# Masked multi-head attention, stacked graph-attention layers and final layer norm

A Trainium2 kernel in raw Bass, and a series of changes to it. Each change is traced through the code, then its result is given.

The kernel runs three stages, each a block of per-engine programs ordered by counting semaphores. The attention stage and the graph-attention and feed-forward stage handle groups of four graphs in alternating even and odd buffers. Results go through the DRAM arrays `hist` and `mask_hist`, and the final stage adds two `hist` entries and normalizes the sum. The tensor engine multiplies high and low float32r parts into the banks of `ps`. The scalar engine evaluates exponentials and GELU, the vector engine evaluates scores, residuals and statistics, and Pool finishes the layer norms.

## The inputs

The reference program's inputs, by name, type and shape:

~~~text
x: float32 [64, 128, 256]
adj: int32 [64, 128, 128]
L0_gnn_Wq: float32 [256, 256]
L0_gnn_Wk: float32 [256, 256]
L0_gnn_Wv: float32 [256, 256]
L0_gnn_Wo: float32 [256, 256]
L1_gnn_attn_w: float32 [3, 512]
L1_gnn_attn_b: float32 [3]
L1_gnn_W1: float32 [3, 256, 1024]
L1_gnn_b1: float32 [3, 1024]
L1_gnn_W2: float32 [3, 1024, 256]
L1_gnn_b2: float32 [3, 256]
L1_gnn_g1: float32 [3, 256]
L1_gnn_beta1: float32 [3, 256]
L1_gnn_g2: float32 [3, 256]
L1_gnn_beta2: float32 [3, 256]
~~~

## The kernel

This version passes the check below. Parts that the changes do not touch are left out, as marked.

~~~python
from contextlib import ExitStack
import concourse.bass as bass
from concourse import mybir
F32 = mybir.dt.float32
F32R = mybir.dt.float32r
I32 = mybir.dt.int32
ALU = mybir.AluOpType
ACT = mybir.ActivationFunctionType
AX = mybir.AxisListType
P = 128
GROUP = 4
EPS = 1e-5
MASKED = -1e30
LOWEST = -3.0e38
def split_product(pe, out, w, x, w_of, x_of):
    terms = [(a, b, k) for k in range(2) for a, b in ((0, 0), (0, 1), (1, 0))]
    for n, (a, b, k) in enumerate(terms):
        last = pe.matmul(out, w_of(w[a], k), x_of(x[b], k), start=(n == 0), stop=(n == len(terms) - 1))
    return last
def gnn_kernel(nc, x_in, adj, Wq, Wk, Wv, Wo, attn_w, attn_b, W1, b1, W2, b2, g1, beta1, g2, beta2, out):
    B, N, D = x_in.shape
    L, F = b1.shape
    NH = 8
    DK = D // NH
    KT = D // P
    FT = F // P
    NG = B // GROUP
    TOK = GROUP * N
    T = L * NG
    SCALE = 1.0 / float(DK) ** 0.5
    assert N == P and KT == 2 and TOK == 512 and FT == 8 and NG % 2 == 0
    hist = nc.dram_tensor("hist", [T + NG, GROUP, N, D], F32).ap()
    mask_hist = nc.dram_tensor("mask_hist", [NG, GROUP, N, N], F32).ap()
    x_g = x_in.rearrange("(t j) p d -> t j p d", j=GROUP)
    adj_g = adj.rearrange("(t j) p m -> t j p m", j=GROUP)
    out_g = out.rearrange("(t j) p d -> t j p d", j=GROUP)
    def layer_of(t):
        l = t >> (NG.bit_length() - 1)
        return l if isinstance(l, int) else nc.s_assert_within(
            l, 0, L - 1, skip_runtime_bounds_check_because="t is a step, below L * NG")
    def block_of(dram, t):
        return dram[bass.ds(t, 1)].rearrange("o j p d -> p (o j) d")
    with ExitStack() as whole:
        def tensor_maker(ctx, stage=""):
            return lambda name, shape, dt=F32: ctx.enter_context(nc.sbuf_tensor(stage + name, shape, dt))
        def sem_maker(ctx):
            return lambda *names: [ctx.enter_context(nc.semaphore(n)) for n in names]
        sb, sems = tensor_maker(whole), sem_maker(whole)
        ps = whole.enter_context(nc.psum_tensor("ps", [P, 8, 512], F32))
        ident = sb("ident", [P, P])
        b1_cols = sb("b1_cols", [P, L, FT])
        affine = sb("affine", [P, L, 5, D])
        b2_rows = sb("b2_rows", [P, L, D])
        half_neg = sb("half_neg", [P, GROUP])
        w1_raw = sb("w1_raw", [P, KT, F])
        w2_raw = sb("w2_raw", [P, FT, D])
        ident_set, const_ld, w_ld, aff_set = sems("ident_set", "const_ld", "w_ld", "aff_set")
        stored = sems("stored_even", "stored_odd")
        def load_layer_weights(e, layer):
            e.dma_start(w1_raw[:], W1[bass.ds(layer, 1)].rearrange("o (k p) f -> p (o k) f", p=P)).then_inc(w_ld, 16)
            e.dma_start(w2_raw[:], W2[bass.ds(layer, 1)].rearrange("o (m p) d -> p (o m) d", p=P)).then_inc(w_ld, 16)
        fence_dve = sb("fence_dve", [P, 64])
        holds = {"dve": 0, "pool": 0}
        fence_pool = sb("fence_pool", [P, 64])
        def hold_dve(e, sem, value):
            e.wait_ge(sem, value)
            n = holds["dve"] = holds["dve"] + 1
            e.memset(fence_dve[:, n:n + 1], 0.0)
        def hold_pool(e, sem, value):
            e.wait_ge(sem, value)
            n = holds["pool"] = holds["pool"] + 1
            e.tensor_tensor(fence_pool[:, n:n + 1], half_neg[:, 0:1], half_neg[:, 0:1], ALU.add)
        def layernorm_on_pool(e, chain, n0, stats, inv, y, dest, done=None):
            e.tensor_scalar(inv[:, 0, :], stats[:, :, 1], EPS, None, ALU.add).then_inc(chain, 1)
            e.tensor_scalar(inv[:, 1, :], stats[:, :, 0], -1.0, None, ALU.mult).then_inc(chain, 1)
            e.wait_ge(chain, n0 + 1)
            e.tensor_tensor(inv[:, 2, :], inv[:, 0, :], half_neg[:], ALU.pow).then_inc(chain, 1)
            e.wait_ge(chain, n0 + 3)
            e.tensor_tensor(inv[:, 3, :], inv[:, 1, :], inv[:, 2, :], ALU.mult).then_inc(chain, 1)
            hold_pool(e, chain, n0 + 4)
            for j in range(GROUP):
                last = e.tensor_scalar(dest[:, j, :], y[:, j, 0:D], inv[:, 2, j:j + 1], inv[:, 3, j:j + 1],
                                       ALU.mult, ALU.add)
            last.then_inc(chain if done is None else done, 1)
        with ExitStack() as ctx:
            sb = tensor_maker(ctx, "att_")
# ... lines 87 to 96 left out
            VW = DK + 2
# ... lines 98 to 120 left out
            S = ps[:, 0:4, 0:2 * N]
            A = [ps[:, 4, :], ps[:, 5, :]]
            PB = [ps[:, 6, :], ps[:, 7, :]]
            def steps(e, body, tail=1):
                with e.Fori(0, NG // 2 - 1) as q:
                    for par in range(2):
                        body(q, par, True)
                body(NG // 2 - 1, 0, True)
                body(NG // 2 - 1, 1, False)
            block = ctx.enter_context(nc.Block())
            @block.sync
            def _(e):
                def load(t, par):
                    e.dma_start(xl[par][:], block_of(x_g, t)).then_inc(x_ld[par], 16)
                    e.dma_start(adjl[par][:], block_of(adj_g, t)).then_inc(x_ld[par], 16)
                for n, w in enumerate((Wq, Wk, Wv, Wo)):
                    e.dma_start(w_raw[:, n], w.rearrange("(k p) n -> p k n", p=P)).then_inc(wa_ld, 16)
                load(0, 0)
                load(1, 1)
                load_layer_weights(e, 0)
                def body(q, par, more):
                    t = 2 * q + par
                    e.wait_ge(masks_made, 2 * (t + 1))
                    e.dma_start(block_of(mask_hist, t), mask1[par][:]).then_inc(mask1_st[par], 16)
                    if more:
                        e.wait_ge(y_out, GROUP * (t + 1))
                        load(t + 2, par)
                    e.wait_ge(ln_out, t + 1)
                    e.dma_start(block_of(hist, t), xo[par][:]).then_inc(stored[par], 16)
                with e.Fori(0, NG // 2 - 1) as q:
                    for par in range(2):
                        body(q, par, True)
                body(NG // 2 - 1, 0, False)
                body(NG // 2 - 1, 1, False)
                for par in range(2):
                    e.wait_ge(mask1_st[par], 16 * (NG // 2))
                    e.wait_ge(stored[par], 16 * (NG // 2))
            @block.gpsimd
            def _(e):
                e.memset(ident[:], 0.0).then_inc(eye_made, 1)
                e.wait_ge(eye_made, 1)
                e.affine_select(out=ident[:], in_=ident[:], compare_op=ALU.not_equal, fill=1.0, base=0,
                                pattern=[[-1, P]], channel_multiplier=1).then_inc(ident_set, 1)
                e.memset(half_neg[:], -0.5).then_inc(eye_made, 1)
                for par in range(2):
                    e.memset(v[par][:], 1.0).then_inc(v_set, 1)
                e.wait_ge(const_ld, 16 * 6 * L)
                e.tensor_tensor(affine[:, :, 2, :], affine[:, :, 1, :], b2_rows[:], ALU.add).then_inc(aff_set, 1)
                e.wait_ge(eye_made, 2)
                def body(q, par, more):
                    t = 2 * q + par
                    e.wait_ge(stored[par], 16 * q)
                    hold_pool(e, mv_out, t + 1)
                    layernorm_on_pool(e, ln_chain, 4 * t, mv[par], inv, y[par], xo[par], ln_out)
                    e.wait_ge(ln_out, t + 1)
                steps(e, body)
            @block.tensor
            def _(e):
                e.wait_ge(ident_set, 1)
                e.wait_ge(wa_split, 2)
                def transposes(q1, par):
                    e.wait_ge(x_ld[par], 32 * (q1 + 1))
                    for k in range(KT):
                        for j in range(GROUP):
                            mm = e.transpose(A[k][:, j * N:(j + 1) * N], xl[par][:, j, k * P:(k + 1) * P], ident[:])
                        mm.then_inc(xT_made, 1)
                def project(t1, par, n):
# ... lines 188 to 193 left out
                    if n < 4:
                        mm = split_product(e, bank, (w_hi, w_lo), xT,
                                           lambda w, k: w[:, n // 2, k, (n % 2) * P:(n % 2 + 1) * P],
                                           lambda x, k: x[:, k, :])
                    else:
                        for h in range(2):
                            j = 2 * (n - 4) + h
                            mm = split_product(e, bank[:, h * D:(h + 1) * D], xT, (w_hi, w_lo),
                                               lambda x, k: x[:, k, j * N:(j + 1) * N],
                                               lambda w, k: w[:, 2, k, :])
                    mm.then_inc(proj_made, 1)
                def scores(par, j):
# ... lines 206 to 210 left out
                    mm.then_inc(s_made, 1)
                def body(q, par, more):
                    t = 2 * q + par
                    for j in range(GROUP):
# ... lines 215 to 255 left out
                        split_product(e, PB[0][:, 0:D], attT, (w_hi, w_lo), lambda x, k: x[:, k, :],
                                      lambda w, k: w[:, 3, k, :]).then_inc(wo_made, 1)
                transposes(0, 0)
                for n in range(4):
# ... lines 260 to 266 left out
            def _(e):
                with nc.allow_non_contiguous_dma(reason="columns of b1, once"):
                    for l in range(L):
                        e.dma_start(b1_cols[:, l, :], b1[l].rearrange("(m p) -> p m", p=P)).then_inc(const_ld, 16)
                for l in range(L):
                    for n, c in ((0, g1), (1, beta1), (3, g2), (4, beta2)):
                        e.dma_start(affine[:, l, n, :], c[l:l + 1, :].to_broadcast([P, D])).then_inc(const_ld, 16)
                    e.dma_start(b2_rows[:, l, :], b2[l:l + 1, :].to_broadcast([P, D])).then_inc(const_ld, 16)
                def xT_hi(t1):
                    for k in range(KT):
                        e.wait_ge(xT_made, 2 * t1 + k + 1)
                        e.copy(xT[0][:, k, :], A[k]).then_inc(xT_hi_out, 1)
                def proj_copy(t1, par, n):
                    e.wait_ge(proj_made, 6 * t1 + n + 1)
                    if n < 4:
                        e.copy(qk[par][:, n, :], A[n % 2]).then_inc(proj_out, 1)
                    else:
                        for h in range(2):
                            ins = e.copy(v[par][:, 2 * (n - 4) + h, :, 0:DK],
                                         A[n % 2][:, h * D:(h + 1) * D].rearrange("p (h d) -> p h d", d=DK))
                        ins.then_inc(proj_out, 1)
                def exps(i, half):
                    for h in range(4 - 4 * half, 8 - 4 * half):
                        ins = e.activation(probs[:, h, :], probs[:, h, :], ACT.Exp, bias=neg_peak[:, h:h + 1], scale=SCALE)
                    ins.then_inc(exped, 1)
                def body(q, par, more):
                    t = 2 * q + par
                    for j in range(GROUP):
                        i = GROUP * t + j
                        e.wait_ge(pT_made, 2 * i + 1)
                        e.copy(probsT[:, 4:8, :].rearrange("p h n -> p (h n)"), PB[1]).then_inc(pT_out_b, 1)
                        if more and j == 1:
                            xT_hi(t + 1)
                        if more and j == 2:
                            proj_copy(t + 1, 1 - par, 0)
                            proj_copy(t + 1, 1 - par, 1)
                        if more and j == 3:
                            proj_copy(t + 1, 1 - par, 4)
                        if more or j < GROUP - 1:
                            e.wait_ge(peaked, i + 2)
                            exps(i + 1, 0)
                        e.wait_ge(attT_made, i + 1)
                        e.copy(attT[0][:].rearrange("p k n -> p (k n)"), PB[1][:, 0:D]).then_inc(attT_hi_out, 1)
                        if more or j < GROUP - 1:
                            exps(i + 1, 1)
                        if more and j == 2:
                            proj_copy(t + 1, 1 - par, 2)
                            proj_copy(t + 1, 1 - par, 3)
                        if more and j == 3:
                            proj_copy(t + 1, 1 - par, 5)
                xT_hi(0)
                for n in range(4):
                    proj_copy(0, 0, n)
                e.wait_ge(v_set, 2)
                e.wait_ge(peaked, 1)
                exps(0, 0)
                exps(0, 1)
                proj_copy(0, 0, 4)
                proj_copy(0, 0, 5)
                steps(e, body)
            @block.vector
            def _(e):
# ... lines 329 to 333 left out
                def make_masks(q1, par, t1, first=False):
                    e.wait_ge(x_ld[par], 32 * (q1 + 1))
                    e.tensor_scalar(mask[par][:], adjl[par][:], 0.0, MASKED, ALU.is_equal, ALU.mult).then_inc(masks_made, 1)
                    for j in range(GROUP):
                        ins = e.tensor_tensor(eye_sum[:, j, :], adjl[par][:, j, :], ident[:], ALU.add)
                    ins.then_inc(eye_added, 1)
                    e.wait_ge(eye_added, t1 + 1)
                    if not first:
                        e.wait_ge(mask1_st[par], 16 * q1)
                    e.tensor_scalar(mask1[par][:], eye_sum[:], 0.0, MASKED, ALU.is_le, ALU.mult).then_inc(masks_made, 1)
                def xT_lo(t1):
                    for k in range(KT):
                        e.wait_ge(xT_hi_out, 2 * t1 + k + 1)
                        e.tensor_tensor(xT[1][:, k, :], A[k], xT[0][:, k, :].bitcast(F32), ALU.subtract).then_inc(xT_lo_out, 1)
                def masked_scores(i, t_, par, j):
                    e.wait_ge(s_made, i + 1)
                    hold_dve(e, masks_made, 2 * t_ + 1)
                    for h in range(NH):
                        r, c = h % 4, h // 4
                        ins = e.tensor_tensor_reduce(out=probs[:, h, :], in0=S[:, r, c * N:(c + 1) * N],
                                                     in1=mask[par][:, j, :], scale=1.0, scalar=LOWEST,
                                                     op0=ALU.add, op1=ALU.max, accum_out=peak[:, h:h + 1])
                    ins.then_inc(scored, 1)
                    e.wait_ge(scored, i + 1)
                    e.tensor_scalar(neg_peak[:], peak[:], -SCALE, None, ALU.mult).then_inc(peaked, 1)
                def body(q, par, more):
                    t = 2 * q + par
                    for j in range(GROUP):
                        i = GROUP * t + j
                        e.wait_ge(pT_made, 2 * i + 2)
                        e.tensor_copy(probsT[:, 0:4, :].rearrange("p h n -> p (h n)"), PB[0]).then_inc(pT_out_a, 1)
                        if more and j == 2:
                            make_masks(q + (par + 1) // 2, 1 - par, t + 1)
                        if more and j == 1:
                            xT_lo(t + 1)
                        if j < GROUP - 1:
                            masked_scores(i + 1, t, par, j + 1)
                        elif more:
                            masked_scores(i + 1, t + 1, 1 - par, 0)
                        e.wait_ge(pv_made, i + 1)
                        pv = PB[0][:, 0:NH * VW].rearrange("p (h w) -> p h w", w=VW)
                        e.reciprocal(rden[:], pv[:, :, DK]).then_inc(den_inv, 1)
                        e.wait_ge(den_inv, i + 1)
                        e.scalar_tensor_tensor(out=att[:].rearrange("p (h d) -> p h d", d=DK), in0=pv[:, :, 0:DK],
                                               scalar=0.0, in1=rden[:].rearrange("p (h o) -> p h o", o=1).to_broadcast([P, NH, DK]),
                                               op0=ALU.max, op1=ALU.mult).then_inc(att_out, 1)
                        e.wait_ge(attT_hi_out, i + 1)
                        e.tensor_tensor(attT[1][:].rearrange("p k n -> p (k n)"), PB[1][:, 0:D],
                                        attT[0][:].rearrange("p k n -> p (k n)").bitcast(F32),
                                        ALU.subtract).then_inc(attT_lo_out, 1)
                        if j == 0:
                            e.wait_ge(ln_out, 2 * q)
                        e.wait_ge(wo_made, i + 1)
                        e.tensor_tensor(y[par][:, j, :], PB[0][:, 0:D], xl[par][:, j, :], ALU.add).then_inc(y_out, 1)
                        e.wait_ge(y_out, i + 1)
                        e.bn_stats(stats[:, j, :], y[par][:, j, :]).then_inc(bn_out, 1)
                    hold_dve(e, bn_out, GROUP * (t + 1))
                    for j in range(GROUP):
                        ins = e.bn_aggr(mv[par][:, j, :], stats[:, j, :])
                    ins.then_inc(mv_out, 1)
                make_masks(0, 0, 0, True)
                xT_lo(0)
                masked_scores(0, 0, 0, 0)
                steps(e, body)
        with ExitStack() as ctx:
            sb = tensor_maker(ctx, "gnn_")
            W = [sb("w1_hi", [P, KT, F], F32R), sb("w1_lo", [P, KT, F], F32R)]
            V = [sb("w2_hi", [P, FT, D], F32R), sb("w2_lo", [P, FT, D], F32R)]
            XW = D + 2
            x = [sb(f"x{i}", [P, GROUP, XW]) for i in range(2)]
            mask = [sb(f"gmask{i}", [P, GROUP, N]) for i in range(2)]
            aw = [sb(f"aw{i}", [P, 2, D]) for i in range(2)]
            ab = [sb(f"ab{i}", [P, 1]) for i in range(2)]
            junk = sb("junk", [P, GROUP, 2, D])
            s_i = sb("s_i", [P, GROUP])
            s_j = sb("s_j", [P, GROUP])
            u = sb("u", [P, GROUP, N])
            top = sb("top", [P, GROUP])
            small = sb("small", [P, 5, GROUP])
            e1 = sb("e1", [P, GROUP, N])
            e2 = sb("e2", [P, GROUP, N])
            pT = sb("pT", [P, GROUP, N])
            rden = sb("grden", [P, GROUP])
            y1 = sb("res1", [P, GROUP, D])
            y2 = sb("res2", [P, GROUP, D])
            norm = sb("norm", [P, GROUP, D])
            h = sb("h", [P, GROUP, D])
            hb = [sb(f"hb{i}", [P, GROUP, D]) for i in range(2)]
            hT = [sb("hT_hi", [P, KT, TOK], F32R), sb("hT_lo", [P, KT, TOK], F32R)]
            g = [sb("g_hi", [P, FT, TOK], F32R), sb("g_lo", [P, FT, TOK], F32R)]
            st1 = sb("st1", [P, GROUP, 6])
            st2 = sb("st2", [P, GROUP, 6])
# ... lines 426 to 429 left out
            g_ld = sems("g_ld_even", "g_ld_odd")
            (w_hi_set, w_split, x_ones, ff1_made, gelu_out, g_lo_out, pT_made, pT_out, agg_made, aij_out, sjT_made,
             u_out, bias_step, bias_out, exp_out, p_out, recip_out, y1_out, bn1_out, mv1_out, ln1, h_out, hb_out,
             hT_made, hT_hi_out, hT_lo_out, ff2_made, y2_out, bn2_out, mv2_out, ln2, norm2_out, x_out) = sems(
                *("g_" + n for n in (
                    "w_hi_set", "w_split", "x_ones", "ff1_made", "gelu_out", "g_lo_out", "pT_made", "pT_out",
                    "agg_made", "aij_out", "sjT_made", "u_out", "bias_step", "bias_out", "exp_out", "p_out",
                    "recip_out", "y1_out", "bn1_out", "mv1_out", "ln1", "h_out", "hb_out", "hT_made", "hT_hi_out",
# ... lines 438 to 440 left out
            AGG = [ps[:, 5, :], ps[:, 6, :]]
            TB = ps[:, 7, :]
            HT = [TB, AGG[0]]
            def steps(e, new_layer, body):
                pairs = NG // 2
                with e.Fori(0, L - 1) as l:
                    new_layer(l, True)
                    with e.Fori(0, pairs) as p:
                        for par in range(2):
                            body(l * pairs + p, par, True, True)
                new_layer(L - 1, False)
                with e.Fori((L - 1) * pairs, L * pairs - 1) as q:
                    for par in range(2):
                        body(q, par, True, True)
                body(L * pairs - 1, 0, True, False)
                body(L * pairs - 1, 1, False, False)
            def ahead(q, par, d):
                return 2 * q + (par + d), (par + d) % 2, q + (par + d) // 2
            block = ctx.enter_context(nc.Block())
            @block.sync
            def _(e):
                def load(t, par, half):
                    e.wait_ge(stored[par], 16 * (half + 1))
                    e.dma_start(x[par][:, :, 0:D], block_of(hist, t)).then_inc(g_ld[par], 16)
                    e.dma_start(mask[par][:], block_of(mask_hist, t & (NG - 1))).then_inc(g_ld[par], 16)
                    l = layer_of(t)
                    e.dma_start(aw[par][:].rearrange("p a d -> p (a d)"),
                                attn_w[bass.ds(l, 1), :].to_broadcast([P, 2 * D])).then_inc(g_ld[par], 16)
                    e.dma_start(ab[par][:], attn_b[bass.ds(l, 1)].rearrange("(a o) -> a o", o=1).to_broadcast([P, 1])).then_inc(g_ld[par], 16)
                def body(q, par, more=True):
                    t = 2 * q + par
                    if more:
                        t1, p1, h1 = ahead(q, par, 1)
                        t3, p3, h3 = ahead(q, par, 3)
                        e.wait_ge(y1_out, GROUP * (t1 + 1))
                        load(t3, p3, h3)
                    e.wait_ge(x_out, t + 1)
                    e.dma_start(block_of(hist, t + NG), xo[par][:]).then_inc(stored[par], 16)
                for t in range(2):
                    load(t, t, 0)
                e.wait_ge(y1_out, GROUP)
                load(2, 0, 1)
                pairs = NG // 2
                with e.Fori(0, L - 1) as l:
                    e.wait_ge(w_split, 2 * (l + 1))
                    load_layer_weights(e, l + 1)
                    with e.Fori(0, pairs) as p:
                        for par in range(2):
                            body(l * pairs + p, par)
                with e.Fori((L - 1) * pairs, L * pairs - 2) as q:
                    for par in range(2):
                        body(q, par)
                body(L * pairs - 2, 0)
                body(L * pairs - 2, 1, False)
                body(L * pairs - 1, 0, False)
                body(L * pairs - 1, 1, False)
                for par in range(2):
                    e.wait_ge(stored[par], 16 * (T + NG) // 2)
            @block.gpsimd
            def _(e):
                for par in range(2):
                    e.memset(x[par][:, :, D:XW], 1.0).then_inc(x_ones, 1)
                e.wait_ge(aff_set, 1)
                def row(l, n):
                    return affine[:, bass.ds(l, 1), n, :].to_broadcast([P, GROUP, D])
                def ln_attention(t1, par1):
                    l = layer_of(t1)
                    hold_pool(e, mv1_out, t1 + 1)
                    layernorm_on_pool(e, ln1, 6 * t1, mv1, inv, y1, norm)
                    e.wait_ge(ln1, 6 * t1 + 5)
                    e.tensor_tensor(norm[:], norm[:], row(l, 0), ALU.mult).then_inc(ln1, 1)
                    e.wait_ge(ln1, 6 * t1 + 6)
                    e.wait_ge(hT_made, 2 * t1)
                    e.tensor_tensor(h[:], norm[:], row(l, 1), ALU.add).then_inc(h_out, 1)
                    e.tensor_tensor(hb[par1][:], norm[:], row(l, 2), ALU.add).then_inc(hb_out, 1)
                    e.wait_ge(hb_out, t1 + 1)
                def ln_ffn(t, par, half):
                    l = layer_of(t)
                    hold_pool(e, mv2_out, t + 1)
                    layernorm_on_pool(e, ln2, 5 * t, mv2, inv, y2, norm, norm2_out)
                    e.wait_ge(norm2_out, t + 1)
                    e.tensor_tensor(norm[:], norm[:], row(l, 3), ALU.mult).then_inc(ln2, 1)
                    e.wait_ge(ln2, 5 * t + 5)
                    e.wait_ge(stored[par], 16 * (half + NG // 2))
                    e.tensor_tensor(xo[par][:], norm[:], row(l, 4), ALU.add).then_inc(x_out, 1)
                    e.wait_ge(x_out, t + 1)
                def body(q, par, a1, a2):
                    if a1:
                        t1, p1, _ = ahead(q, par, 1)
                        ln_attention(t1, p1)
                    ln_ffn(2 * q + par, par, q)
                ln_attention(0, 0)
                steps(e, lambda l, more: None, body)
            @block.tensor
            def _(e):
                def probs_T(t1):
                    e.wait_ge(p_out, t1 + 1)
                    for j in range(GROUP):
                        mm = e.transpose(TB[:, j * N:(j + 1) * N], e1[:, j, :], ident[:])
                    mm.then_inc(pT_made, 1)
# ... lines 541 to 546 left out
                def spread_sj(t2):
                    e.wait_ge(aij_out, t2 + 1)
                    for j in range(GROUP):
                        mm = e.transpose(TB[:, j * N:(j + 1) * N], s_j[:, j:j + 1].to_broadcast([P, N]), ident[:])
                    mm.then_inc(sjT_made, 1)
                def transpose_h(t1):
                    e.wait_ge(h_out, t1 + 1)
                    for k in range(KT):
                        for j in range(GROUP):
                            mm = e.transpose(HT[k][:, j * N:(j + 1) * N], h[:, j, k * P:(k + 1) * P], ident[:])
                        mm.then_inc(hT_made, 1)
                def ffn2(t, j):
                    e.wait_ge(y2_out, GROUP * t + (j - 1 if j >= 2 else 0))
                    terms = [(m, a, b) for m in range(FT) for a, b in ((0, 0), (0, 1), (1, 0))]
                    for n, (m, a, b) in enumerate(terms):
                        mm = e.matmul(FF2[j % 2], g[a][:, m, j * N:(j + 1) * N], V[b][:, m, :],
                                      start=(n == 0), stop=(n == len(terms) - 1))
                    mm.then_inc(ff2_made, 1)
                def body(q, par, a1, a2):
                    t = 2 * q + par
                    t1, p1, _ = ahead(q, par, 1)
                    e.wait_ge(hT_hi_out, 2 * (t + 1))
                    e.wait_ge(hT_lo_out, 2 * (t + 1))
                    e.wait_ge(w_split, 2 * (layer_of(t) + 1))
                    for m in range(FT):
                        if m >= 3:
                            e.wait_ge(g_lo_out, FT * t + m - 2)
                        split_product(e, FF1[FFB[m]], W, hT, lambda w, k: w[:, k, m * P:(m + 1) * P],
                                      lambda x_, k: x_[:, k, :]).then_inc(ff1_made, 1)
                        if m == 3 and a1:
                            probs_T(t1)
                        if m == 5 and a1:
                            aggregate(t1, p1)
                    if a2:
                        spread_sj(t + 2)
                    e.wait_ge(g_lo_out, FT * (t + 1))
                    for j in range(GROUP):
                        if j == 3 and a1:
                            if a2:
                                e.wait_ge(u_out, t + 3)
                            transpose_h(t1)
                        ffn2(t, j)
                e.wait_ge(x_ones, 2)
                spread_sj(0)
                probs_T(0)
                aggregate(0, 0)
                spread_sj(1)
                e.wait_ge(u_out, 2)
                transpose_h(0)
                steps(e, lambda l, more: None, body)
            @block.scalar
            def _(e):
                def copy_pT(t1):
                    e.wait_ge(pT_made, t1 + 1)
                    e.copy(pT[:].rearrange("p j n -> p (j n)"), TB).then_inc(pT_out, 1)
                def exps(t2):
                    e.wait_ge(bias_out, t2 + 1)
                    for j in range(GROUP):
                        e.activation(e1[:, j, :], u[:, j, :], ACT.Exp, bias=small[:, 3, j:j + 1])
                        ins = e.activation(e2[:, j, :], u[:, j, :], ACT.Exp, bias=small[:, 4, j:j + 1], scale=0.2)
                    ins.then_inc(exp_out, 1)
                def hT_hi(t1):
                    for k in range(KT):
                        e.wait_ge(hT_made, 2 * t1 + k + 1)
                        e.copy(hT[0][:, k, :], HT[k]).then_inc(hT_hi_out, 1)
                def body(q, par, a1, a2):
                    t = 2 * q + par
                    l = layer_of(t)
                    for m in range(FT):
                        e.wait_ge(ff1_made, 8 * t + m + 1)
                        bias = b1_cols[:, bass.ds(l, 1), m]
                        e.activation(g[0][:, m, :], FF1[FFB[m]], ACT.Gelu, bias=bias)
                        e.activation(FF1[FFB[m]], FF1[FFB[m]], ACT.Gelu, bias=bias).then_inc(gelu_out, 1)
                        if m == 3 and a1:
                            copy_pT(t + 1)
                    if a2:
                        exps(t + 2)
                    if a1:
                        hT_hi(t + 1)
                exps(0)
                copy_pT(0)
                exps(1)
                hT_hi(0)
                steps(e, lambda l, more: None, body)
            @block.vector
            def _(e):
                def attention_sums(t2, par2, half2, j):
                    if j == 0:
                        e.wait_ge(g_ld[par2], 64 * (half2 + 1))
                    for n, s in ((0, s_i), (1, s_j)):
                        ins = e.tensor_tensor_reduce(out=junk[:, j, n, :], in0=x[par2][:, j, 0:D], in1=aw[par2][:, n, :],
                                                     scale=1.0, scalar=0.0, op0=ALU.mult, op1=ALU.add,
                                                     accum_out=s[:, j:j + 1])
                    if j == GROUP - 1:
                        ins.then_inc(aij_out, 1)
                def masked_sums(t2, par2):
                    hold_dve(e, sjT_made, t2 + 1)
                    for j in range(GROUP):
                        ins = e.tensor_tensor_reduce(out=u[:, j, :], in0=TB[:, j * N:(j + 1) * N], in1=mask[par2][:, j, :],
                                                     scale=1.0, scalar=LOWEST, op0=ALU.add, op1=ALU.max,
                                                     accum_out=top[:, j:j + 1])
                    ins.then_inc(u_out, 1)
                    e.wait_ge(aij_out, t2 + 1)
                    e.tensor_scalar(small[:, 0, :], s_i[:], ab[par2][:, 0:1], None, ALU.add).then_inc(bias_step, 1)
                    e.wait_ge(bias_step, 3 * t2 + 1)
                    e.wait_ge(u_out, t2 + 1)
                    e.tensor_tensor(small[:, 1, :], top[:], small[:, 0, :], ALU.add).then_inc(bias_step, 1)
                    e.wait_ge(bias_step, 3 * t2 + 2)
                    e.scalar_tensor_tensor(out=small[:, 2, :], in0=small[:, 1, :], scalar=0.2, in1=small[:, 1, :],
# ... lines 656 to 660 left out
                def probs_max(t1):
                    e.wait_ge(exp_out, t1 + 1)
                    e.tensor_tensor(e1[:], e1[:], e2[:], ALU.max).then_inc(p_out, 1)
                def residual1(t1, par1, j):
# ... lines 665 to 669 left out
                    e.scalar_tensor_tensor(out=y1[:, j, :], in0=bank[:, 0:D], scalar=rden[:, j:j + 1],
                                           in1=x[par1][:, j, 0:D], op0=ALU.mult, op1=ALU.add).then_inc(y1_out, 1)
                def stats1(t1, j):
                    e.wait_ge(y1_out, GROUP * t1 + j + 1)
                    e.bn_stats(st1[:, j, :], y1[:, j, :]).then_inc(bn1_out, 1)
                def attention_out(t1, par1):
# ... lines 676 to 685 left out
                    for j in range(GROUP):
                        ins = e.bn_aggr(mv1[:, j, :], st1[:, j, :])
                    ins.then_inc(mv1_out, 1)
                def residual2(t, par, j):
                    n = GROUP * t + j
                    if j == 0:
                        e.wait_ge(hb_out, t + 1)
                        e.wait_ge(norm2_out, t)
                    e.wait_ge(ff2_made, n + 1)
                    e.tensor_tensor(y2[:, j, :], FF2[j % 2], hb[par][:, j, :], ALU.add).then_inc(y2_out, 1)
                def stats2(t, j):
                    e.wait_ge(y2_out, GROUP * t + j + 1)
                    e.bn_stats(st2[:, j, :], y2[:, j, :]).then_inc(bn2_out, 1)
                def gelu_lo(t, m):
                    e.wait_ge(gelu_out, 8 * t + m + 1)
                    e.tensor_tensor(g[1][:, m, :], FF1[FFB[m]], g[0][:, m, :].bitcast(F32), ALU.subtract).then_inc(g_lo_out, 1)
                def hT_lo(t1):
                    for k in range(KT):
                        e.wait_ge(hT_hi_out, 2 * t1 + k + 1)
                        e.tensor_tensor(hT[1][:, k, :], HT[k], hT[0][:, k, :].bitcast(F32), ALU.subtract).then_inc(hT_lo_out, 1)
                def body(q, par, a1, a2):
                    t = 2 * q + par
                    t1, p1, _ = ahead(q, par, 1)
                    t2, p2, h2 = ahead(q, par, 2)
                    if a1:
                        probs_max(t1)
                    for m in range(6):
                        gelu_lo(t, m)
                        if m < GROUP and a2:
                            attention_sums(t2, p2, h2, m)
                    if a1:
                        attention_out(t1, p1)
                    gelu_lo(t, 6)
                    gelu_lo(t, 7)
                    if a2:
                        masked_sums(t2, p2)
                    residual2(t, par, 0)
                    residual2(t, par, 1)
                    stats2(t, 0)
                    residual2(t, par, 2)
                    stats2(t, 1)
                    if a1:
                        hT_lo(t1)
                    stats2(t, 2)
                    residual2(t, par, 3)
                    stats2(t, 3)
                    hold_dve(e, bn2_out, GROUP * (t + 1))
                    for j in range(GROUP):
                        ins = e.bn_aggr(mv2[:, j, :], st2[:, j, :])
                    ins.then_inc(mv2_out, 1)
                def new_layer(l, more):
                    e.wait_ge(w_ld, 32 * (l + 1))
                    e.tensor_copy(W[0][:], w1_raw[:]).then_inc(w_hi_set, 1)
                    e.tensor_copy(V[0][:], w2_raw[:]).then_inc(w_hi_set, 1)
                    e.wait_ge(w_hi_set, 2 * l + 1)
                    e.tensor_tensor(W[1][:], w1_raw[:], W[0][:].bitcast(F32), ALU.subtract).then_inc(w_split, 1)
                    e.wait_ge(w_hi_set, 2 * l + 2)
                    e.tensor_tensor(V[1][:], w2_raw[:], V[0][:].bitcast(F32), ALU.subtract).then_inc(w_split, 1)
                for j in range(GROUP):
                    attention_sums(0, 0, 0, j)
                masked_sums(0, 0)
# ... lines 747 to 751 left out
                hT_lo(0)
                steps(e, new_layer, body)
        with ExitStack() as ctx:
            sb = tensor_maker(ctx, "fin_")
            NB = 4
# ... lines 757 to 763 left out
            written = sems(*(f"f_written{i}" for i in range(NB)))
            sum_out, bn_out, mv_out, chain, fin = sems("f_sum", "f_bn", "f_mv", "f_chain", "f_fin")
            block = ctx.enter_context(nc.Block())
            @block.sync
            def _(e):
                with e.Fori(0, NG // NB) as c:
                    for b in range(NB):
                        t = NB * c + b
                        e.wait_ge(fin, t + 1 + FIN_FREE - NB)
                        e.dma_start(xa[b][:], block_of(hist, t)).then_inc(ld[b], 16)
                        e.dma_start(xb[b][:], block_of(hist, t + T)).then_inc(ld[b], 16)
            @block.scalar
            def _(e):
                with e.Fori(0, NG // NB) as c:
                    for b in range(NB):
                        e.wait_ge(fin, NB * c + b + 1 + FIN_FREE)
                        e.dma_start(block_of(out_g, NB * c + b), res[b][:]).then_inc(written[b], 16)
                for b in range(NB):
                    e.wait_ge(written[b], 16 * (NG // NB))
            @block.vector
            def _(e):
                with e.Fori(0, NG // NB) as c:
                    for b in range(NB):
                        t = NB * c + b
                        e.wait_ge(ld[b], 32 * (c + 1))
                        e.tensor_tensor(xa[b][:], xa[b][:], xb[b][:], ALU.add).then_inc(sum_out, 1)
                        e.wait_ge(sum_out, t + 1)
                        for j in range(GROUP):
                            ins = e.bn_stats(st[b % 2][:, j, :], xa[b][:, j, :])
                        ins.then_inc(bn_out, 1)
                        e.wait_ge(fin, t + FIN_FREE - 1)
                        hold_dve(e, bn_out, t + 1)
                        for j in range(GROUP):
                            ins = e.bn_aggr(mv[b % 2][:, j, :], st[b % 2][:, j, :])
                        ins.then_inc(mv_out, 1)
            @block.gpsimd
            def _(e):
                e.sem_inc(fin, FIN_FREE)
                with e.Fori(0, NG // NB) as c:
                    for b in range(NB):
                        t = NB * c + b
                        e.wait_ge(written[b], 16 * c)
                        hold_pool(e, mv_out, t + 1)
                        layernorm_on_pool(e, chain, 4 * t, mv[b % 2], inv, xa[b], res[b], fin)
                        e.wait_ge(fin, FIN_FREE + t + 1)
FFB = [0, 1, 2, 0, 1, 2, 0, 1]
FIN_FREE = 4
def kernel(**inputs):
    import numpy as np
    import concourse.bacc as bacc
    from concourse.bass_utils import run_bass_kernel_spmd
    nc = bacc.Bacc("TRN2", target_bir_lowering=False, num_devices=1)
    names = ["x", "adj", "L0_gnn_Wq", "L0_gnn_Wk", "L0_gnn_Wv", "L0_gnn_Wo", "L1_gnn_attn_w", "L1_gnn_attn_b",
             "L1_gnn_W1", "L1_gnn_b1", "L1_gnn_W2", "L1_gnn_b2", "L1_gnn_g1", "L1_gnn_beta1", "L1_gnn_g2",
             "L1_gnn_beta2"]
    arrays, args = {}, []
    for name in names:
        a = np.ascontiguousarray(inputs[name])
        arrays[f"in_{name}"] = a
        args.append(nc.dram_tensor(f"in_{name}", a.shape, mybir.dt.from_np(a.dtype), kind="ExternalInput").ap())
    out = nc.dram_tensor("out", arrays["in_x"].shape, F32, kind="ExternalOutput").ap()
# ... lines 825 to 828 left out
~~~

## The check

Each version is built for the chip and then run in the instruction-level simulator with its race detector on. The run must end, and the outputs must be finite and agree with the reference within bounds. A version can fail by a data race (a PSUM bank conflict among them), a semaphore race, a deadlock, NaN or inf, wrong values, a read of memory that it has not written, or a refusal by the build. The simulator fills memory that was never written with NaN and refuses most reads of bytes that still belong to an earlier tile.

## Change 1, to the kernel above

~~~diff
--- before.py
+++ after.py
@@ -729,8 +729,8 @@
                     stats2(t, 2)
                     residual2(t, par, 3)
                     stats2(t, 3)
-                    hold_dve(e, bn2_out, GROUP * (t + 1))
-                    for j in range(GROUP):
+                    for j in range(GROUP):
+                        e.wait_ge(bn2_out, GROUP * t + j + 1)
                         ins = e.bn_aggr(mv2[:, j, :], st2[:, j, :])
                     ins.then_inc(mv2_out, 1)
                 def new_layer(l, more):
@@ -791,8 +791,8 @@
                         for j in range(GROUP):
                             ins = e.bn_stats(st[b % 2][:, j, :], xa[b][:, j, :])
                         ins.then_inc(bn_out, 1)
+                        e.wait_ge(bn_out, t + 1)
                         e.wait_ge(fin, t + FIN_FREE - 1)
-                        hold_dve(e, bn_out, t + 1)
                         for j in range(GROUP):
                             ins = e.bn_aggr(mv[b % 2][:, j, :], st[b % 2][:, j, :])
                         ins.then_inc(mv_out, 1)
@@ -802,8 +802,8 @@
                 with e.Fori(0, NG // NB) as c:
                     for b in range(NB):
                         t = NB * c + b
+                        e.wait_ge(mv_out, t + 1)
                         e.wait_ge(written[b], 16 * c)
-                        hold_pool(e, mv_out, t + 1)
                         layernorm_on_pool(e, chain, 4 * t, mv[b % 2], inv, xa[b], res[b], fin)
                         e.wait_ge(fin, FIN_FREE + t + 1)
 FFB = [0, 1, 2, 0, 1, 2, 0, 1]
~~~

In the feed-forward and final stages the change drops the dummy instructions of three holds, waits on `bn2_out` before each `bn_aggr`, and puts the final stage's `bn_out` and `mv_out` waits ahead of the `fin` and `written` waits. Two things are to be checked: whether every `bn_aggr` in both stages reads only completed statistics, and whether Pool's first reads of `mv[b % 2]` in `layernorm_on_pool` are all ordered after `mv_out`.

`stats2(t, j)` raises `bn2_out` once per slice, in the order 0 to 3, so slice `j` of step `t` is increment `GROUP * t + j + 1`. That is the value awaited before the `bn_aggr` that reads `st2[:, j, :]`. `mv2` is free by then, because `residual2` at `j == 0` waited for `norm2_out` to reach `t`. In the final stage `bn_out` rises once per step, on the fourth `bn_stats` of the in-order vector queue. Both the `bn_out` and the `fin` wait stand ahead of all four `bn_aggr`, so their order does not matter.

Pool reads `mv[b % 2]` first in the two `tensor_scalar` instructions that fill `inv[:, 0, :]` and `inv[:, 1, :]`. Both stand behind `e.wait_ge(mv_out, t + 1)` in Pool's queue, and the wait on `written[b]` between them only delays Pool. The vector engine needs `fin` at `t + 3`, which is 4 plus `t - 1` finished steps. Those end with step `t - 2`, so awaiting `mv_out` first closes no circle.

Verdict: it passes the check.

Result: the version passed the check.

## Change 2, to the kernel above

~~~diff
--- before.py
+++ after.py
@@ -59,17 +59,14 @@
         def load_layer_weights(e, layer):
             e.dma_start(w1_raw[:], W1[bass.ds(layer, 1)].rearrange("o (k p) f -> p (o k) f", p=P)).then_inc(w_ld, 16)
             e.dma_start(w2_raw[:], W2[bass.ds(layer, 1)].rearrange("o (m p) d -> p (o m) d", p=P)).then_inc(w_ld, 16)
-        fence_dve = sb("fence_dve", [P, 64])
-        holds = {"dve": 0, "pool": 0}
-        fence_pool = sb("fence_pool", [P, 64])
+        fence_dve = sb("fence_dve", [P, 1])
+        fence_pool = sb("fence_pool", [P, 1])
         def hold_dve(e, sem, value):
             e.wait_ge(sem, value)
-            n = holds["dve"] = holds["dve"] + 1
-            e.memset(fence_dve[:, n:n + 1], 0.0)
+            e.memset(fence_dve[:], 0.0)
         def hold_pool(e, sem, value):
             e.wait_ge(sem, value)
-            n = holds["pool"] = holds["pool"] + 1
-            e.tensor_tensor(fence_pool[:, n:n + 1], half_neg[:, 0:1], half_neg[:, 0:1], ALU.add)
+            e.tensor_tensor(fence_pool[:], half_neg[:, 0:1], half_neg[:, 0:1], ALU.add)
         def layernorm_on_pool(e, chain, n0, stats, inv, y, dest, done=None):
             e.tensor_scalar(inv[:, 0, :], stats[:, :, 1], EPS, None, ALU.add).then_inc(chain, 1)
             e.tensor_scalar(inv[:, 1, :], stats[:, :, 0], -1.0, None, ALU.mult).then_inc(chain, 1)
@@ -404,7 +401,7 @@
             mask = [sb(f"gmask{i}", [P, GROUP, N]) for i in range(2)]
             aw = [sb(f"aw{i}", [P, 2, D]) for i in range(2)]
             ab = [sb(f"ab{i}", [P, 1]) for i in range(2)]
-            junk = sb("junk", [P, GROUP, 2, D])
+            junk = sb("junk", [P, D])
             s_i = sb("s_i", [P, GROUP])
             s_j = sb("s_j", [P, GROUP])
             u = sb("u", [P, GROUP, N])
@@ -634,7 +631,7 @@
                     if j == 0:
                         e.wait_ge(g_ld[par2], 64 * (half2 + 1))
                     for n, s in ((0, s_i), (1, s_j)):
-                        ins = e.tensor_tensor_reduce(out=junk[:, j, n, :], in0=x[par2][:, j, 0:D], in1=aw[par2][:, n, :],
+                        ins = e.tensor_tensor_reduce(out=junk[:], in0=x[par2][:, j, 0:D], in1=aw[par2][:, n, :],
                                                      scale=1.0, scalar=0.0, op0=ALU.mult, op1=ALU.add,
                                                      accum_out=s[:, j:j + 1])
                     if j == GROUP - 1:
~~~

The change shrinks `fence_dve` and `fence_pool` to one column shared by all holds, and `junk` to one row block that every `tensor_tensor_reduce` in `attention_sums` writes. Two things are to be checked: whether successive writes of the single fence columns are ordered on their engines, and whether successive writes of `junk` within and across `attention_sums` calls are ordered.

`hold_dve` issues `e.memset(fence_dve[:], 0.0)` with no `then_inc`, so it takes a wait that rests on a later vector instruction to show that it ended. Behind each `masked_scores` fence stands such a wait, on `scored`. The `bn_out` fence at the end of `body` is followed by four `bn_aggr` raising `mv_out`. In the next step at `j == 0` the vector engine waits on the tensor engine's `pT_made`, copies `probsT`, then waits on `s_made` and `masks_made`. It never awaits `mv_out` or `pT_out_a`, no printed line makes `pT_made` or `s_made` depend on them, and this mask was written before the fence.

The Trainium skill's page "VectorE: DVE Perf Modes" says an instruction that is not held can start before its predecessor finishes. The `masks_made` memset thus rewrites the column unordered. Both write 0.0 and no printed line reads it, so a chip would not be harmed. Pool's fences in this stage have `chain` and `ln_out` waits between them.

`junk` is a second fault: `n` = 0 and 1 write one block back to back without a wait. That is the second stage, so the fence is met first.

Verdict: it fails with a data race.

Result: the version failed with a data race.

~~~text
RaceCondition: Single-core race (core 0)
WRITE(fence_dve) without proper synchronization with prior op WRITE(fence_dve) which is DVE instruction #133, but this WRITE is only synchronized with DVE instructions through #132.
Prior Instruction I-1884 : DVE Memset wait:S[bn_out]>=R[DVE_tmp_1881] out=[dt.float32@fence_dve_set:[[1, 128], [1, 1]]] mode=Const constant=0 
Current Instruction I-1899 : DVE Memset wait:S[masks_made]>=R[DVE_tmp_1769] out=[dt.float32@fence_dve_set:[[1, 128], [1, 1]]] mode=Const constant=0 
~~~

## Change 3, to the kernel above

~~~diff
--- before.py
+++ after.py
@@ -567,7 +567,6 @@
                     t1, p1, _ = ahead(q, par, 1)
                     e.wait_ge(hT_hi_out, 2 * (t + 1))
                     e.wait_ge(hT_lo_out, 2 * (t + 1))
-                    e.wait_ge(w_split, 2 * (layer_of(t) + 1))
                     for m in range(FT):
                         if m >= 3:
                             e.wait_ge(g_lo_out, FT * t + m - 2)
@@ -593,7 +592,9 @@
                 spread_sj(1)
                 e.wait_ge(u_out, 2)
                 transpose_h(0)
-                steps(e, lambda l, more: None, body)
+                def new_layer(l, more):
+                    e.wait_ge(w_split, 2 * (l + 1))
+                steps(e, new_layer, body)
             @block.scalar
             def _(e):
                 def copy_pT(t1):
~~~

The change moves the tensor engine's wait on `w_split` from every step's `body` into a `new_layer` function that `steps` calls once per layer. Two things are to be checked: whether that one wait, with its value of `l`, precedes every matmul of the layer that reads `W` or `V`, and whether the vector engine can reach that `w_split` count without work the tensor engine issues after the wait.

`steps` calls `new_layer(l, True)` ahead of each layer's inner loop and `new_layer(L - 1, False)` ahead of the last layer's steps. Layer `l` holds the steps `l * NG` to `(l + 1) * NG - 1`, for which `layer_of(t)` is `l`, so the value `2 * (l + 1)` is the one `body` used. The tensor engine's printed reads of `W` are the `FF1` products in `body`, and those of `V` are in `ffn2(t, j)`. Both work on step `t` itself, never on `t1`, so they all stand behind the wait.

The vector engine raises `w_split` twice in its own `new_layer`, after finishing the preceding step. The printed tensor-engine work that step needs is `ff1_made` and `ff2_made` for `t`, `pT_made` and `hT_made` for `t + 1` and `sjT_made` for `t + 2`. The tensor engine issues all of it inside `body` for `t`, ahead of the moved wait. For layer 0, `spread_sj`, `probs_T(0)`, `aggregate(0, 0)` and `transpose_h(0)` precede `steps`. The load of a layer's weights waits for the previous layer's `w_split`, behind the sync queue's waits for the steps of still earlier layers, so no circle forms.

Verdict: it passes the check.

Result: the version passed the check.

## Change 4, to the kernel above

~~~diff
--- before.py
+++ after.py
@@ -559,6 +559,8 @@
                     e.wait_ge(y2_out, GROUP * t + (j - 1 if j >= 2 else 0))
                     terms = [(m, a, b) for m in range(FT) for a, b in ((0, 0), (0, 1), (1, 0))]
                     for n, (m, a, b) in enumerate(terms):
+                        if j == 0 and (a, b) == (0, 0):
+                            e.wait_ge(g_lo_out, FT * t + m + 1)
                         mm = e.matmul(FF2[j % 2], g[a][:, m, j * N:(j + 1) * N], V[b][:, m, :],
                                       start=(n == 0), stop=(n == len(terms) - 1))
                     mm.then_inc(ff2_made, 1)
@@ -567,6 +569,8 @@
                     t1, p1, _ = ahead(q, par, 1)
                     e.wait_ge(hT_hi_out, 2 * (t + 1))
                     e.wait_ge(hT_lo_out, 2 * (t + 1))
+                    if a1:
+                        probs_T(t1)
                     e.wait_ge(w_split, 2 * (layer_of(t) + 1))
                     for m in range(FT):
                         if m >= 3:
~~~

The change adds a wait on `g_lo_out` for each `m` of `ffn2` at `j == 0`, and a call of `probs_T(t1)` before the `FF1` matmuls in the tensor engine's `body`. Two things are to be checked: whether each added `g_lo_out` value is reached and covers the `g` slices read, and whether `pT_made` and the writes of `TB` stay in step with the count `copy_pT` waits for.

`body` passes `e.wait_ge(g_lo_out, FT * (t + 1))`, which is `8t + 8`, before any `ffn2(t, j)`. The added values run from `8t + 1` to `8t + 8`, so each is already reached. Increment `8t + m + 1` is `gelu_lo(t, m)`, which reads `g[0][:, m, :]` and writes `g[1][:, m, :]`. This place holds.

`probs_T` puts four transposes into `TB`, bank 7, and raises `pT_made` once. The call under `if m == 3 and a1:` remains, so each such step raises it twice. `probs_T(0)` before the loop gives 1; at `t = 0` the new call gives 2 and the one at `m == 3` gives 3. `copy_pT(1)` waits only for 2, met before any `FF1` product is complete. The scalar engine reaches it after `ff1_made` 4, which the product at `m == 3` raises just before the second set of transposes.

Nothing orders `e.copy` from `TB` after that set. The Trainium skill's page "PSUM — Partial Sum Buffer" calls a TensorE write beside a ScalarE read in one bank and quadrant a collision, which a chip does not arbitrate.

Verdict: it fails with a data race.

Result: the version failed with a data race.

~~~text
PsumBankConflict: PSUM bank conflict (core 0): Activation READ(ps) and the earlier PE WRITE(ps) both use PSUM bank 7, partitions 0-31, and nothing orders them: the earlier instruction is PE instruction #3000 and engine Activation is only synchronized with PE instructions through #2996. Two engines may not access one 2048-byte PSUM bank within the same 32-partition quadrant at the same time, reads included and whether or not their bytes overlap (here partitions 0-127 on PE and 0-127 on Activation): the bank is one single-ported RAM per partition and the hardware does not arbitrate. On trn2 the NEFF runs to completion and NRT reports TRAINIUM_NC_ERROR_TYPE_PSUM_COLLISION (NRT_EXEC_COMPLETED_WITH_ERR, code 1004), a colliding read can return corrupted data and a colliding Activation or DVE write is mostly dropped; measured for every pairing of a PE write, an Activation read or write and a DVE read or write in one block, clean across quadrants and across banks. Order the two with a semaphore wait, or put them on different banks. (neuron-cc's scheduler fences such pairs, in a pass concourse does not run; Tile serializes the accesses to each PSUM bank.)
[cut]
~~~
